# Reordering of the start-up loads, first normalisation and PE warm-up work ahead of the attention loop

A Trainium2 kernel in raw Bass, reviewed for correctness before it was run.

## The reference

~~~python
import numpy as np
import jax
import jax.numpy as jnp
def _softmax(x, axis=-1):
    return jax.nn.softmax(x, axis=axis)
def _gelu(x):
    return jax.nn.gelu(x, approximate=True)
def _silu(x):
    return jax.nn.silu(x)
def _sigmoid(x):
    return jax.nn.sigmoid(x)
def _layernorm(x, axis=-1, eps=1e-05):
    m = jnp.mean(x, axis=axis, keepdims=True)
    v = jnp.var(x, axis=axis, keepdims=True)
    return (x - m) / jnp.sqrt(v + eps)
def _scatter_add(tgt, idx, src, axis=0):
    return tgt.at[idx].add(src)
def _segment_sum(src, seg, n):
    return jax.ops.segment_sum(src, seg, n)
kernel_name = 'mk_hybrid_d1_jaxref_r8_9f1d19'
def setup_inputs(seed: int=0):
    np.random.seed(seed)
    _w = jnp.asarray
    def _L0_attn_a_setup():
        import jax, jax.numpy as jnp
        import numpy as np
        HIDDEN = 256
        HEADS = 16
        HEAD_DIM = HIDDEN // HEADS
        key = jax.random.key(seed)
        ks = jax.random.split(key, 9)
        B, S = (1, 512)
        scale = 1.0 / np.sqrt(HIDDEN)
        x = jax.random.normal(ks[0], (B, S, HIDDEN), dtype=jnp.float32)
        Wq = jax.random.normal(ks[1], (HIDDEN, HIDDEN), dtype=jnp.float32) * scale
        Wk = jax.random.normal(ks[2], (HIDDEN, HIDDEN), dtype=jnp.float32) * scale
        Wv = jax.random.normal(ks[3], (HIDDEN, HIDDEN), dtype=jnp.float32) * scale
        Wo = jax.random.normal(ks[4], (HIDDEN, HIDDEN), dtype=jnp.float32) * scale
        bq = jax.random.normal(ks[5], (HIDDEN,), dtype=jnp.float32) * 0.01
        bk = jax.random.normal(ks[6], (HIDDEN,), dtype=jnp.float32) * 0.01
        bv = jax.random.normal(ks[7], (HIDDEN,), dtype=jnp.float32) * 0.01
        bo = jax.random.normal(ks[8], (HIDDEN,), dtype=jnp.float32) * 0.01
        return {'x': x, 'Wq': Wq, 'bq': bq, 'Wk': Wk, 'bk': bk, 'Wv': Wv, 'bv': bv, 'Wo': Wo, 'bo': bo}
    _L0_attn_a_in = _L0_attn_a_setup()
    def _L0_attn_b_setup():
        import jax, jax.numpy as jnp
        import numpy as np
        DECAY = 0.95
        def smear(x, decay):
            a = jnp.full_like(x, decay)
            def combine(c1, c2):
                a1, b1 = c1
                a2, b2 = c2
                return (a1 * a2, a2 * b1 + b2)
            _, y = jax.lax.associative_scan(combine, (a, x), axis=1)
            return y
        key = jax.random.key(seed)
        ks = jax.random.split(key, 5)
        B, S, E, M = (4, 512, 256, 256)
        x = jax.random.normal(ks[0], (B, S, E), dtype=jnp.float32)
        s = 0.02
        Wv = jax.random.normal(ks[1], (E, M), dtype=jnp.float32) * s
        Wg = jax.random.normal(ks[2], (E, M), dtype=jnp.float32) * s
        bg = jnp.zeros((M,), dtype=jnp.float32)
        Wq = jax.random.normal(ks[3], (E, M), dtype=jnp.float32) * s
        bq = jnp.zeros((M,), dtype=jnp.float32)
        Wo = jax.random.normal(ks[4], (M, E), dtype=jnp.float32) * s
        return {'x': x, 'Wv': Wv, 'Wg': Wg, 'bg': bg, 'Wq': Wq, 'bq': bq, 'Wo': Wo}
    _L0_attn_b_in = _L0_attn_b_setup()
    def _L0_ffn_setup():
        import jax, jax.numpy as jnp
        import numpy as np
        B, S, D, H = (4, 256, 256, 1024)
        def fwht(x):
            orig_shape = x.shape
            n = orig_shape[-1]
            x = x.reshape(-1, n)
            h = 1
            while h < n:
                xb = x.reshape(-1, n // (2 * h), 2, h)
                a = xb[:, :, 0, :]
                b = xb[:, :, 1, :]
                x = jnp.stack([a + b, a - b], axis=2).reshape(-1, n)
                h *= 2
            scale = jnp.asarray(1.0 / np.sqrt(n), dtype=x.dtype)
            return (x * scale).reshape(orig_shape)
        key = jax.random.key(seed)
        kx, k1, k2, k3 = jax.random.split(key, 4)
        x = jax.random.normal(kx, (B, S, D), dtype=jnp.float32)
        W1 = jax.random.normal(k1, (H, D), dtype=jnp.float32) * (1.0 / np.sqrt(D))
        W2 = jax.random.normal(k2, (D, H), dtype=jnp.float32) * (1.0 / np.sqrt(H))
        W3 = jax.random.normal(k3, (H, D), dtype=jnp.float32) * (1.0 / np.sqrt(D))
        return {'x': x, 'W1': W1, 'W2': W2, 'W3': W3}
    _L0_ffn_in = _L0_ffn_setup()
    _d = {'L0_attn_a_x': _L0_attn_a_in['x'], 'L0_attn_a_Wq': _L0_attn_a_in['Wq'], 'L0_attn_a_bq': _L0_attn_a_in['bq'], 'L0_attn_a_Wk': _L0_attn_a_in['Wk'], 'L0_attn_a_bk': _L0_attn_a_in['bk'], 'L0_attn_a_Wv': _L0_attn_a_in['Wv'], 'L0_attn_a_bv': _L0_attn_a_in['bv'], 'L0_attn_a_Wo': _L0_attn_a_in['Wo'], 'L0_attn_a_bo': _L0_attn_a_in['bo'], 'L0_attn_b_Wv': _L0_attn_b_in['Wv'], 'L0_attn_b_Wg': _L0_attn_b_in['Wg'], 'L0_attn_b_bg': _L0_attn_b_in['bg'], 'L0_attn_b_Wq': _L0_attn_b_in['Wq'], 'L0_attn_b_bq': _L0_attn_b_in['bq'], 'L0_attn_b_Wo': _L0_attn_b_in['Wo'], 'L0_ffn_W1': _L0_ffn_in['W1'], 'L0_ffn_W2': _L0_ffn_in['W2'], 'L0_ffn_W3': _L0_ffn_in['W3']}
    _x0 = _d['L0_attn_a_x']
    _d['L0_attn_a_x'] = jax.random.normal(jax.random.fold_in(jax.random.key(seed), 1), (4, 512, 256), dtype=_x0.dtype)
    del _x0
    return _d
def reference(L0_attn_a_x, L0_attn_a_Wq, L0_attn_a_bq, L0_attn_a_Wk, L0_attn_a_bk, L0_attn_a_Wv, L0_attn_a_bv, L0_attn_a_Wo, L0_attn_a_bo, L0_attn_b_Wv, L0_attn_b_Wg, L0_attn_b_bg, L0_attn_b_Wq, L0_attn_b_bq, L0_attn_b_Wo, L0_ffn_W1, L0_ffn_W2, L0_ffn_W3):
    def _L0_attn_a_ref(x, Wq, bq, Wk, bk, Wv, bv, Wo, bo):
        import jax, jax.numpy as jnp
        import numpy as np
        HIDDEN = 256
        HEADS = 16
        HEAD_DIM = HIDDEN // HEADS
        B, S, D = x.shape
        H, Hd = (HEADS, HEAD_DIM)
        Q = (x @ Wq.T + bq).reshape(B, S, H, Hd).transpose(0, 2, 1, 3)
        K = (x @ Wk.T + bk).reshape(B, S, H, Hd).transpose(0, 2, 1, 3)
        V = (x @ Wv.T + bv).reshape(B, S, H, Hd).transpose(0, 2, 1, 3)
        scores = jnp.einsum('bhqd,bhkd->bhqk', Q, K) / jnp.sqrt(jnp.float32(Hd))
        attn = jax.nn.softmax(scores, axis=-1)
        out = jnp.einsum('bhqk,bhkd->bhqd', attn, V)
        out = out.transpose(0, 2, 1, 3).reshape(B, S, D)
        return out @ Wo.T + bo
    def _L0_attn_b_ref(x, Wv, Wg, bg, Wq, bq, Wo):
        import jax, jax.numpy as jnp
        import numpy as np
        DECAY = 0.95
        def smear(x, decay):
            a = jnp.full_like(x, decay)
            def combine(c1, c2):
                a1, b1 = c1
                a2, b2 = c2
                return (a1 * a2, a2 * b1 + b2)
            _, y = jax.lax.associative_scan(combine, (a, x), axis=1)
            return y
        scale = jnp.float32(np.sqrt(1.0 - DECAY))
        gate = jax.nn.sigmoid(jnp.einsum('bse,em->bsm', x, Wg) + bg)
        store = jnp.einsum('bse,em->bsm', x, Wv) * gate * scale
        mem = smear(store, DECAY)
        que = jax.nn.sigmoid(jnp.einsum('bse,em->bsm', x, Wq) + bq)
        load = mem * que * scale
        return jnp.einsum('bsm,me->bse', load, Wo)
    def _L0_ffn_ref(x, W1, W2, W3):
        import jax, jax.numpy as jnp
        import numpy as np
        B, S, D, H = (4, 256, 256, 1024)
        def fwht(x):
            orig_shape = x.shape
            n = orig_shape[-1]
            x = x.reshape(-1, n)
            h = 1
            while h < n:
                xb = x.reshape(-1, n // (2 * h), 2, h)
                a = xb[:, :, 0, :]
                b = xb[:, :, 1, :]
                x = jnp.stack([a + b, a - b], axis=2).reshape(-1, n)
                h *= 2
            scale = jnp.asarray(1.0 / np.sqrt(n), dtype=x.dtype)
            return (x * scale).reshape(orig_shape)
        up_gate = jnp.einsum('bsd,hd->bsh', x, W1)
        up_lin = jnp.einsum('bsd,hd->bsh', x, W3)
        hidden = jax.nn.silu(up_gate) * up_lin
        hidden = fwht(hidden)
        out = jnp.einsum('bsh,dh->bsd', hidden, W2)
        return out
    x = L0_attn_a_x
    x = x + _L0_attn_a_ref(_layernorm(x, axis=-1), L0_attn_a_Wq, L0_attn_a_bq, L0_attn_a_Wk, L0_attn_a_bk, L0_attn_a_Wv, L0_attn_a_bv, L0_attn_a_Wo, L0_attn_a_bo)
    x = x + _L0_ffn_ref(_layernorm(x, axis=-1), L0_ffn_W1, L0_ffn_W2, L0_ffn_W3)
    x = x + _L0_attn_b_ref(_layernorm(x, axis=-1), L0_attn_b_Wv, L0_attn_b_Wg, L0_attn_b_bg, L0_attn_b_Wq, L0_attn_b_bq, L0_attn_b_Wo)
    x = x + _L0_ffn_ref(_layernorm(x, axis=-1), L0_ffn_W1, L0_ffn_W2, L0_ffn_W3)
    return x
_drawn_inputs = setup_inputs
def setup_inputs(seed=0):
    import zlib
    import numpy as np
    out = dict(_drawn_inputs(seed))
    spreads = {'L0_attn_b_bg': (0.0, 0.8), 'L0_attn_b_bq': (0.0, 0.8)}
    factors = {'L0_attn_a_bq': 35.527,
     'L0_attn_a_bk': 64.0,
     'L0_attn_a_bv': 4.592,
     'L0_attn_a_bo': 4.596,
     'L0_attn_b_Wv': 8.0,
     'L0_attn_b_Wg': 8.0,
     'L0_attn_b_Wq': 8.0,
     'L0_attn_b_Wo': 8.0}
    for name, (base, spread) in spreads.items():
        noise = np.random.default_rng([zlib.crc32(name.encode()), seed]).standard_normal(out[name].shape)
        drawn = base * np.exp(spread * noise) if base else spread * noise
        out[name] = jnp.asarray(drawn.astype(out[name].dtype))
    for name, factor in factors.items():
        out[name] = (out[name] * factor).astype(out[name].dtype)
    return out
~~~

## The kernel before

This version passed the check below.

Parts that the change does not touch are left out, as marked.

~~~python
from contextlib import ExitStack
import concourse.bass as bass
from concourse import mybir
F32 = mybir.dt.float32
F32R = mybir.dt.float32r
ALU = mybir.AluOpType
ACT = mybir.ActivationFunctionType
AX = mybir.AxisListType
P = 128
BATCH, SEQ, D = 4, 512, 256
HEADS, HD = 16, 16
HID = 1024
TT = SEQ // P
KD = D // P
GROUPS = 4
GH = HEADS // GROUPS
PAIRS = HEADS // 2
FT = HID // P
STEPS = PAIRS * TT
LEAD = 13
LAST_GROUP = BATCH * GROUPS
LN_AT = (30, 0)
QK_AT = ((2, 4), (6, 8), (10, 12), (14, 16))
OUT_AT = ((18,), (22, 24))
V_AT = ((20,), (26, 28))
MAX_AT = 5
NORM_AT = (24, 19, 19)
STAT_AT = (18, 12, 12)
PLACE_AT = 29
SPLIT_AT = STEPS - LEAD
HALF = 64
KROWS, MROW = 3 * HD, 3 * HD
ROW_OF = ((0, 0, 1), (0, 1, 0))
LAG = 2
DMA = 16
EPS = 1e-5
DECAY = 0.95
HAD_AT = (4, 5, 6, 8)
FILL = 448
MSCALE = float((1.0 - DECAY) ** 0.5)
QI, KI = 0, 1
QDMAS = 6 * DMA
def build(nc, x, wq, wk, wv, wo, bqk_d, bv, bo, mv_, mg, mq, bgq_d, mo, w1, w2, w3, ident_d, had_d, out):
    ctx = ExitStack()
    with ctx:
        def sb(name, shape, dt=F32):
            return ctx.enter_context(nc.sbuf_tensor(name, shape, dt))
        def sem(name):
            return ctx.enter_context(nc.semaphore(name))
        X = sb("X", [P, BATCH * TT, D])
        XNs = sb("XNs", [P, TT, D])
        xf = sb("xf", [P, KD, SEQ])
        xTh = sb("xTh", [P, 2, KD, SEQ], F32R)
        xTl = sb("xTl", [P, 2, KD, SEQ], F32R)
        ring = sb("ring", [P, 2, 2, PAIRS, SEQ], F32R)
        PR = sb("PR", [P, 8, SEQ])
        Vp = sb("Vp", [P, TT, HEADS, 2 * HD])
        vst = sb("vst", [P, TT, D])
        qf = sb("qf", [P, 2, SEQ])
        qh = sb("qh", [P, 2, SEQ], F32R)
        ql = sb("ql", [P, 2, SEQ], F32R)
        OT = sb("OT", [P, SEQ // 32, 32])
        OTn = sb("OTn", [P, SEQ // 32, 32])
        AOf = sb("AOf", [P, SEQ])
        AOh = sb("AOh", [P, 4, SEQ], F32R)
        AOl = sb("AOl", [P, 4, SEQ], F32R)
        WAh = sb("WAh", [P, 3, KD, D], F32R)
        WAl = sb("WAl", [P, 3, KD, D], F32R)
        WOh = sb("WOh", [P, 2, D], F32R)
        WOl = sb("WOl", [P, 2, D], F32R)
        W2h = sb("W2h", [P, FT, D], F32R)
        W2l = sb("W2l", [P, FT, D], F32R)
        bqk = sb("bqk", [P, 4])
        bgq = sb("bgq", [P, 4])
        bvt = sb("bvt", [P, D])
        bot = sb("bot", [P, D])
        ident = sb("ident", [P, P])
        had = sb("had", [P, P])
        mxr = sb("mxr", [P, 2, 2, 2 * TT])
        ms = sb("ms", [P, 2, 2, 2 * TT])
        mT = sb("mT", [32, P])
        rec = sb("rec", [P, SEQ // 32])
        bst = sb("bst", [P, BATCH * TT, 6])
        mom = sb("mom", [P, BATCH * TT, 2])
        veps = sb("veps", [P, BATCH * TT])
        rstd = sb("rstd", [P, BATCH * TT])
        eps = sb("eps", [P, BATCH * TT])
        mhalf = sb("mhalf", [P, BATCH * TT])
        decay = sb("decay", [P, 1])
        spare = sb("spare", [P, 1])
        PS = ctx.enter_context(nc.psum_tensor("PS", [P, 8, SEQ], F32))
        KQ0, QK0 = 0, 3
        QK_BANK, V_BANK, HAD_BANK = (2, 6, 7, 0), (1, 2), (0, 1, 2, 6)
        OB, MB = PS[:, 6, :], PS[:, 7, :]
        wscr = nc.dram_tensor("weight_scratch", [3, P, KD * HID], F32, kind="Internal").ap()
        W_UP, W_LIN, W_MEM = range(3)
        def parts(slot):
            v = ring[:, :, :, :, :].rearrange("p u q a n -> p (u q a n)")
            n = KD * HID
            return v[:, 2 * slot * n:(2 * slot + 1) * n], v[:, (2 * slot + 1) * n:(2 * slot + 2) * n]
        def quarter(slot, i):
            return tuple(v[:, i * SEQ:(i + 1) * SEQ] for v in parts(slot))
        x_in = [sem(f"x_in{b}") for b in range(BATCH)]
        first_in = [sem(f"first_in{t}") for t in range(TT)]
        first_xns, wq_in, wk_in = (sem(n) for n in ("first_xns", "wq_in", "wk_in"))
        wv_in, wo_in, bias_in, ident_in, const_in, w2_in, ones_in = (
            sem(n) for n in ("wv_in", "wo_in", "bias_in", "ident_in", "const_in", "w2_in", "ones_in"))
        one_done, zero_done, vone_done, pool_init, whi_done, wlo_done, wol_done = (
            sem(n) for n in ("one_done", "zero_done", "vone_done", "pool_init", "whi_done", "wlo_done", "wol_done"))
        had_ready, fly_done, w2h_done, w2l_done = (
            sem(n) for n in ("had_ready", "fly_done", "w2h_done", "w2l_done"))
        bst_done, mom_done, veps_done, rstd_done, xns_ready, lnT_ready, x_f, x_hi, x_lo = (
            sem(n) for n in ("bst_done", "mom_done", "veps_done", "rstd_done", "xns_ready", "lnT_ready", "x_f", "x_hi",
                             "x_lo"))
        qk_ready, qk_f, qk_hi, qk_lo, v_ready, v_copied, vp_ready, bo_added = (
            sem(n) for n in ("qk_ready", "qk_f", "qk_hi", "qk_lo", "v_ready", "v_copied", "vp_ready", "bo_added"))
        ring_in = [sem(f"ring_in{n}") for n in range(4)]
        s1_ready, max_done, mh_done, ml_done, mps_ready, mt_ready, mrow_in = (
            sem(n) for n in ("s1_ready", "max_done", "mh_done", "ml_done", "mps_ready", "mt_ready", "mrow_in"))
        st_ready, exp_done, av_done, ot_done, rec_done, otn_done, aof_ready, aoh_done, aol_done, wo_ready, x_done = (
            sem(n) for n in ("st_ready", "exp_done", "av_done", "ot_done", "rec_done", "otn_done", "aof_ready",
                             "aoh_done", "aol_done", "wo_ready", "x_done"))
        scr_w = [sem(f"scr_w{g}") for g in range(3)]
        w_in = [sem(f"w_in{g}") for g in range(3)]
        lhi_done, llo_done, mem_hi, mem_lo = (sem(n) for n in ("lhi_done", "llo_done", "mem_hi", "mem_lo"))
        g_ready, u_ready, sg_done, hf_done, hh_done, hl_done, y_ready = (
            sem(n) for n in ("g_ready", "u_ready", "sg_done", "hf_done", "hh_done", "hl_done", "y_ready"))
        bg_ready, bq_ready, bv_ready, bsg_done, bsq_done, bst2_done, scan_done, load_done, lh_done, ll_done = (
            sem(n) for n in ("bg_ready", "bq_ready", "bv_ready", "bsg_done", "bsq_done", "bst2_done", "scan_done",
                             "load_done", "lh_done", "ll_done"))
        out_done = sem("out_done")
        def rows(qk, n_part, blk):
            return [slice(HALF * blk + i, HALF * blk + KROWS, 3) for i, p in enumerate(ROW_OF[qk]) if p == n_part]
        def by_half(v, raw):
            if raw:
                return v.rearrange("p (c k b) -> p c b k", b=2, k=HALF)
            return v.rearrange("p k (c n) -> p (k c) n", n=P).rearrange("p c (b k) -> p c b k", b=2)
        def split_tile(b, n, part):
            t, more = ((qh, AOh), (ql, AOl))[part]
            return more[:, n % 2, :] if b == 0 and n > 1 else t[:, n % 2, :]
        def ring_rows(b, n, part):
            mt, qk = n // 2, n % 2
            return [(ring[r, b % 2, qk, 4 * mt:4 * mt + 4, :].bitcast(F32),
                     split_tile(b, n, part)[HALF * blk:HALF * blk + HALF, :].bitcast(F32))
                    for blk in range(2) for r in rows(qk, part, blk)]
        def hadamard_part(j):
            return X[:, 2 * TT + 2 * j:2 * TT + 2 * j + 2, :].rearrange("p t n -> p (t n)")
        block = ctx.enter_context(nc.Block())
        @block.sync
        def _(sp):
            xv = x.rearrange("b (t p) d -> b p t d", p=P)
            for t in range(2):
                sp.dma_start(X[:, t, :], xv[0, :, t, :]).then_inc(first_in[t], DMA)
            sp.dma_start(qf[:, 0, :].rearrange("p (k n) -> p k n", k=KD),
                         wq.rearrange("(k p) n -> p k n", p=P)).then_inc(wq_in, DMA)
            sp.dma_start(ident[:, :], ident_d).then_inc(ident_in, DMA)
            sp.wait_ge(wq_in, DMA)
            sp.dma_start(had[:, :], had_d).then_inc(w2_in, DMA)
            sp.dma_start(PR[:, 0:4, :].rearrange("p a (u n) -> p (a u) n", n=D),
                         w2.rearrange("(f p) n -> p f n", p=P)).then_inc(w2_in, DMA)
            sp.wait_ge(one_done, 1)
            for u in range(2):
                for blk in range(2):
                    r = HALF * blk + MROW
                    sp.dma_start(ring[r:r + 2, u, KI, :, :].bitcast(F32),
                                 AOf[0:2, :].unsqueeze(1).broadcast_to([2, PAIRS, SEQ])).then_inc(ones_in, DMA)
            sp.dma_start(X[:, TT:2 * TT, :], xv[1, :, :, :]).then_inc(x_in[1], DMA)
            sp.dma_start(bvt[:, :], bv.partition_broadcast(P)).then_inc(const_in, DMA)
            sp.dma_start(bot[:, :], bo.partition_broadcast(P)).then_inc(const_in, DMA)
            sp.dma_start(bgq[:, :], bgq_d).then_inc(const_in, DMA)
            def ring_load(b, n):
                for part in range(2):
                    sp.wait_ge((qk_hi, qk_lo)[part], 4 * b + n + 1)
                    for args in ring_rows(b, n, part):
                        sp.dma_start(*args).then_inc(ring_in[n], DMA)
            def max_rows(S):
                b, g = S // GROUPS, S % GROUPS
                sp.wait_ge(mt_ready, S + 1)
                for blk in range(2):
                    r = HALF * blk + MROW
                    sp.dma_start(ring[r:r + 2, b % 2, QI, 2 * g:2 * g + 2, :].bitcast(F32),
                                 mT[16 * blk:16 * blk + 16, :]).then_inc(mrow_in, DMA)
            def weights_in(w):
                sp.wait_ge(scr_w[w], (4 if w == W_MEM else 1) * DMA)
                sp.dma_start(parts(w)[1].bitcast(F32), wscr[w, :, :]).then_inc(w_in[w], DMA)
            def layout(w, j, k, src):
                sp.dma_start(wscr[w, :, j * SEQ:(j + k) * SEQ].rearrange("p (k n) -> p k n", k=KD),
                             src.rearrange("(k p) n -> p k n", p=P)).then_inc(scr_w[w], DMA)
            ring_load(0, 0)
            for n in range(2):
                sp.wait_ge(ring_in[n], QDMAS)
            ring_load(0, 2)
            ring_load(0, 3)
            max_rows(0)
            for b in range(BATCH):
                for s in range(STEPS):
                    if b == 0 and s == 0:
                        layout(W_UP, 0, 4, w1)
                        layout(W_LIN, 0, 4, w3)
                    if b == 0 and s == 9:
                        sp.wait_ge(w2l_done, FT // 2)
                        for c in range(2, BATCH):
                            sp.dma_start(X[:, c * TT:(c + 1) * TT, :], xv[c, :, :, :]).then_inc(x_in[c], DMA)
                    if b == BATCH - 1 and s == 0:
                        sp.wait_ge(st_ready, 2 * STEPS * b)
                        weights_in(W_UP)
                        weights_in(W_LIN)
                    if s % 8 == MAX_AT:
                        S = (STEPS * b + s + LEAD) // 8 - 1
                        if S < LAST_GROUP:
                            max_rows(S)
                    if b == 0 and s == 24:
                        for j, src in enumerate((mv_, mg, mq, mo)):
                            layout(W_MEM, j, 1, src)
                    if b < BATCH - 1:
                        for n in range(4):
                            if s == QK_AT[n][-1] + 2:
                                ring_load(b + 1, n)
            sp.wait_ge(st_ready, 2 * STEPS * BATCH)
            weights_in(W_MEM)
            ov = out.rearrange("b (t p) d -> b p t d", p=P)
            for c in range(BATCH):
                for half in range(2):
                    sp.wait_ge(x_done, 2 * (3 * BATCH + c) + half + 1)
                    sp.dma_start(ov[c, :, 2 * half:2 * half + 2, :], X[:, c * TT + 2 * half:c * TT + 2 * half + 2, :])\
                        .then_inc(out_done, DMA)
            sp.wait_ge(out_done, 2 * DMA * BATCH)
        @block.tensor
        def _(pe):
# ... lines 230 to 279 left out
                mm(PS[:, QK0 + i % 3, :], ring[r:r + KROWS, b % 2, QI, p, t * P:(t + 1) * P],
                   ring[r:r + KROWS, b % 2, KI, p, :], True, True).then_inc(s1_ready, 1)
            def score_kq(K, h):
                b, S, i = K // STEPS, K // 8, K % 8
                kt, p = i // 2, 2 * (S % GROUPS) + i % 2
                j, r = 2 * K + h, HALF * h
                mm(PS[:, KQ0 + j % 3, :], ring[r:r + MROW + 2, b % 2, KI, p, kt * P:(kt + 1) * P],
                   ring[r:r + MROW + 2, b % 2, QI, p, :], True, True).then_inc(st_ready, 1)
            def wait_qk(U, h):
                if U % 16 == 0 and h == 0:
                    b, mt = U // STEPS, U % STEPS // 16
                    pe.wait_ge(ring_in[2 * mt], QDMAS * (b + 1))
                    pe.wait_ge(ring_in[2 * mt + 1], QDMAS * (b + 1))
                if 2 * U + h >= 3:
                    pe.wait_ge(max_done, 2 * U + h - 2)
            def wait_kq(K, h):
                if K % 8 == 0 and h == 0:
                    pe.wait_ge(mrow_in, 2 * DMA * (K // 8 + 1))
                if K == 0 and h == 0:
                    pe.wait_ge(ones_in, 4 * DMA)
                if 2 * K + h >= 3:
                    pe.wait_ge(exp_done, 2 * K + h - 2)
            def weigh_values(a):
                S, kt = a // 4, a % 4
                g = S % GROUPS
                pe.wait_ge(exp_done, 4 * a + 4)
                if kt == 0:
                    pe.wait_ge(vp_ready, S + 1)
                    if S:
                        pe.wait_ge(ot_done, S)
                for j in range(GH):
                    last = mm(OB[32 * j:32 * j + 32, :], Vp[:, kt, GH * g + j, :], PR[:, (4 * a + j) % 8, :],
                              kt == 0, kt == TT - 1)
                last.then_inc(av_done, 1)
            def keep_busy(count, bank, n):
                for _ in range(count):
                    mm(bank[:, 0:n], AOf[:, 0:P], AOf[:, 0:n], True, True)
            pe.wait_ge(one_done, 1)
            keep_busy(7, MB, SEQ)
            pe.wait_ge(ident_in, DMA)
            for t in range(TT):
                pe.wait_ge(first_xns, t + 1)
                for dt in range(KD):
                    last = nc.tensor.transpose(PS[:, dt, t * P:(t + 1) * P], XNs[:, t, dt * P:(dt + 1) * P], ident[:, :])
                    if t == TT - 1:
                        last.then_inc(lnT_ready, 1)
                if t < TT - 1:
                    keep_busy(1, MB, P)
            keep_busy(1, MB, SEQ)
            for n in range(4):
                if n < 2:
                    pe.wait_ge(wlo_done, n + 1)
                project_qk(0, n, range(6), PS[:, QK_BANK[n], :])
            pe.wait_ge(wlo_done, 3)
            for half in range(2):
                if half:
                    pe.wait_ge(qk_lo, 1)
                for part in range(2):
                    project_v(0, half, part, PS[:, V_BANK[half], :])
            keep_busy(6, PS[:, 5, :], SEQ)
            pe.wait_ge(qk_hi, 4)
            pe.wait_ge(qk_lo, 4)
            for U in range(LEAD):
                for h in range(2):
                    wait_qk(U, h)
                    score_qk(U, h)
                if U == 4:
                    pe.wait_ge(fly_done, 3)
                    pe.wait_ge(v_copied, 2)
                if U in HAD_AT:
                    j = HAD_AT.index(U)
                    mm(PS[:, HAD_BANK[j], :], had[:, :], PR[:, 4 + j, :], True, True).then_inc(had_ready, 1)
                elif U < 8:
                    keep_busy(1, MB, FILL)
                elif U == LEAD - 2:
                    pe.wait_ge(xns_ready, 1)
                    pe.wait_ge(mt_ready, 1)
                    ln_transpose(0, MB)
                else:
                    pe.wait_ge(w2h_done, 3)
                    keep_busy(1, PS[:, 2, :], FILL)
                if U == 8:
                    pe.wait_ge(ml_done, 1)
                    nc.tensor.transpose(MB[0:32, 0:P], ms[:, :, :, :].rearrange("p a b k -> p (a b k)"), ident[:, :])\
                        .then_inc(mps_ready, 1)
            pe.wait_ge(w2h_done, FT // 2)
            def shared_bank(K, b, s):
                more, turned = b < BATCH - 1, K + LEAD
                if s == LN_AT[0] and more:
                    pe.wait_ge(xns_ready, b + 2)
                    pe.wait_ge(mt_ready, turned // 8)
                    ln_transpose(0, MB)
                if s == LN_AT[1]:
                    pe.wait_ge(x_f, 2 * b + 1)
                    ln_transpose(1, MB)
                if s % 8 == MAX_AT:
                    S = turned // 8 - 1
                    if S < LAST_GROUP:
                        pe.wait_ge(ml_done, S + 1)
                        pe.wait_ge(mt_ready, S)
                        if s // 8 == 0 and more:
                            pe.wait_ge(qk_f, 4 * b + 1)
                        elif s // 8 == 0:
                            pe.wait_ge(x_f, 2 * (b + 1))
                        elif s // 8 == 1 and more:
                            pe.wait_ge(qk_f, 4 * b + 3)
                        elif s // 8 == 2 and more:
                            pe.wait_ge(v_copied, 2 * (b + 1) + 1)
                        elif s // 8 == 2:
                            pe.wait_ge(x_done, 2 * b - 1)
                        elif more:
                            pe.wait_ge(v_copied, 2 * (b + 2))
                        nc.tensor.transpose(MB[0:32, 0:P], ms[:, :, :, :].rearrange("p a b k -> p (a b k)"),
                                            ident[:, :]).then_inc(mps_ready, 1)
                for n in range(4):
                    if s in QK_AT[n] and more:
                        if s == QK_AT[n][0]:
                            if n == 0:
                                pe.wait_ge(x_f, 2 * (b + 1))
# ... lines 399 to 546 left out
        def _(act):
# ... lines 548 to 560 left out
            def qk_split(b, n):
                act.wait_ge(qk_f, 4 * (b - 1) + n + 1)
                act.wait_ge(ring_in[(n + 2) % 4], QDMAS * (b + (n > 1)))
                hi(qh[:, n % 2, :], qf[:, n % 2, :]).then_inc(qk_hi, 1)
            def v_evacuate(b, half, bank=MB):
# ... lines 566 to 584 left out
            for i in range(2):
                act.wait_ge((wq_in, wk_in)[i], DMA)
                hi(by_half(WAh[:, i, :, :], False), by_half(qf[:, i, :], True)).then_inc(whi_done, 1)
            act.wait_ge(wv_in, DMA)
# ... lines 589 to 593 left out
            for n in range(4):
# ... lines 595 to 597 left out
                if n == 1:
                    for part, ready in ((0, qk_hi), (1, qk_lo)):
                        act.wait_ge(ready, 2)
                        for args in ring_rows(0, 1, part):
                            act.dma_start(*args).then_inc(ring_in[1], DMA)
            for half in range(2):
                v_evacuate(0, half, PS[:, V_BANK[half], :])
            for n in range(2):
                act.wait_ge(ring_in[n], QDMAS)
            for e in range(2):
                for j in range(GH):
# ... lines 609 to 675 left out
            def mem_chunk(n, par):
# ... lines 677 to 680 left out
                def gate(m):
                    sigmoid(PR[:, m, :], PS[:, 3 * m + 1, :], bgq[:, m:m + 1], bg_ready, m, bsg_done)
                def query(m):
                    sigmoid(PR[:, 2 + m, :], PS[:, 3 * m + 2, :], bgq[:, 2 + m:3 + m], bq_ready, m, bsq_done)
                def load_hi(m):
                    act.wait_ge(load_done, KD * c0 + m + 1)
# ... lines 687 to 689 left out
                gate(1)
                load_hi(0)
                for dt in range(KD):
                    ln_evacuate(n + BATCH + 1, dt, PS[:, 6 + dt, :])
                for dt in range(KD):
                    ln_hi(n + BATCH + 1, dt, 1 - par)
                query(1)
                load_hi(1)
            act.wait_ge(const_in, 3 * DMA)
            for c in range(BATCH):
                ffn_chunk(c, c, c % 2, False)
            for c in range(BATCH):
                mem_chunk(BATCH + c, c % 2)
            for c in range(BATCH):
                ffn_chunk(2 * BATCH + c, BATCH + c, c % 2, c == BATCH - 1)
        @block.vector
        def _(dve):
            def pause():
                nc.vector.memset(spare[:, :], 0.0)
            def tile_statistics(x_tile, column):
                return nc.vector.bn_stats(bst[:, column, :], X[:, x_tile, :])
            def moments(n0, count, n):
                dve.wait_ge(bst_done, n)
                pause()
                for t in range(count):
                    last = nc.vector.bn_aggr(mom[:, n0 + t, :], bst[:, n0 + t, :])
                last.then_inc(mom_done, 1)
            def statistics(X0, n0, count, n):
                for t in range(count):
                    last = tile_statistics(X0 + t, n0 + t)
                last.then_inc(bst_done, 1)
                moments(n0, count, n)
            def normalise_tile(x_tile, column, t):
                return nc.vector.tensor_scalar(XNs[:, t, :], X[:, x_tile, :], mom[:, column:column + 1, 0],
                                               rstd[:, column:column + 1], ALU.subtract, ALU.mult)
            def normalise(X0, n0, L):
                if L:
                    dve.wait_ge(lnT_ready, 2 * L)
                for t in range(TT):
                    last = normalise_tile(X0 + t, n0 + t, t)
                last.then_inc(xns_ready, 1)
            def lo(dst, src, h):
                return nc.vector.tensor_tensor(dst, src, h.bitcast(F32), ALU.subtract)
            def row_max(U, h):
                S, p, t = U // 8, U // TT % 2, U % TT
                i, blk = 2 * U + h, 1 - h
                dve.wait_ge(s1_ready, i + 1)
                if U % 8 == 0 and h == 0 and S >= 2:
                    dve.wait_ge(ml_done, S - 1)
                nc.vector.tensor_reduce(mxr[:, S % 2, blk, TT * p + t:TT * p + t + 1], PS[:, QK0 + i % 3, :], AX.X,
                                        ALU.max, negate=True).then_inc(max_done, 1)
            nc.vector.memset(AOf[:, :], 1.0).then_inc(one_done, 1)
            nc.vector.memset(OTn[:, :, :], 0.0).then_inc(zero_done, 1)
            nc.vector.memset(decay[:, :], DECAY)
            for t in range(TT):
                dve.wait_ge(first_in[t], DMA)
                last = tile_statistics(t, t)
            last.then_inc(bst_done, 1)
            moments(0, TT, 1)
            for i in range(2):
                dve.wait_ge(whi_done, i + 1)
                lo(by_half(WAl[:, i, :, :], False), by_half(qf[:, i, :], True), by_half(WAh[:, i, :, :], False))\
                    .then_inc(wlo_done, 1)
                if i == 0:
                    dve.wait_ge(rstd_done, 1)
                    for t in range(TT):
                        normalise_tile(t, t, t).then_inc(first_xns, 1)
            for dt in range(KD):
                dve.wait_ge(x_hi, dt + 1)
                lo(xTl[:, 0, dt, :], PS[:, dt, :], xTh[:, 0, dt, :]).then_inc(x_lo, 1)
            dve.wait_ge(whi_done, 3)
            lo(WAl[:, 2, :, :].rearrange("p k n -> p (k n)"), xf[:, 0, :],
               WAh[:, 2, :, :].rearrange("p k n -> p (k n)")).then_inc(wlo_done, 1)
            dve.wait_ge(bias_in, 2 * DMA)
            for n in range(4):
                if n == 2:
                    dve.wait_ge(x_in[1], DMA)
                    statistics(TT, TT, TT, 2)
                dve.wait_ge(qk_hi, n + 1)
                nc.vector.scalar_tensor_tensor(split_tile(0, n, 1), PS[:, QK_BANK[n], :], bqk[:, n:n + 1],
                                               split_tile(0, n, 0).bitcast(F32), ALU.add, ALU.subtract)\
                    .then_inc(qk_lo, 1)
            for U in range(LEAD):
                for h in range(2):
                    row_max(U, h)
            def transpose_out(S):
                dve.wait_ge(av_done, 4 * S + 4)
                if S:
                    dve.wait_ge(otn_done, S)
                else:
                    dve.wait_ge(wol_done, 1)
                nc.vector.transpose(OT[:, :, :].rearrange("p a c -> p (a c)"), OB).then_inc(ot_done, 1)
            def reciprocal_sum(S):
                dve.wait_ge(ot_done, S + 1)
                nc.vector.reciprocal(rec[:, :], OT[:, :, HD]).then_inc(rec_done, 1)
            def transpose_back(S):
                dve.wait_ge(otn_done, S + 1)
                if S > 1:
                    dve.wait_ge(aol_done, S // 2)
                nc.vector.transpose(AOf[:, :], OTn[:, :, :].rearrange("p a c -> p (a c)")).then_inc(aof_ready, 1)
            def add_attention(b, half, bank=MB):
                dve.wait_ge(wo_ready, 2 * b + half + 1)
                dve.wait_ge(bo_added, b + 1)
                v = X[:, TT * b + 2 * half:TT * b + 2 * half + 2, :].rearrange("p t n -> p (t n)")
                nc.vector.tensor_tensor(v, v, bank, ALU.add).then_inc(x_done, 1)
            def w_split_hi(w, i):
                if i == 0:
                    dve.wait_ge(w_in[w], DMA)
                h, raw = quarter(w, i)
                nc.vector.tensor_copy(h, raw.bitcast(F32)).then_inc(lhi_done, 1)
            for K in range(STEPS * BATCH):
                b, s = K // STEPS, K % STEPS
                for h in range(2):
                    if K + LEAD < STEPS * BATCH:
                        row_max(K + LEAD, h)
                    if b and h == 0:
                        for half in range(2):
                            if s == OUT_AT[half][-1] + 1:
                                add_attention(b - 1, half)
                S = K // 8 - 1
                if S >= 0:
                    if s % 8 == 1:
                        transpose_out(S)
                    if s % 8 == 2:
                        reciprocal_sum(S)
                    if s % 8 == 4 and S % 2:
# ... lines 816 to 818 left out
                if b < BATCH - 1 and STAT_AT[b] <= s < STAT_AT[b] + 4:
                    t, c = s - STAT_AT[b], (b + 2) % BATCH
                    if t == 0 and c:
                        dve.wait_ge(x_in[c], DMA)
                    elif t == 0:
                        dve.wait_ge(x_done, 2)
# ... lines 825 to 831 left out
            S = LAST_GROUP - 1
# ... lines 833 to 837 left out
            def ffn_chunk(n, f0, c4, X0, last, split_mem=False, prepared=False):
                for f in range(FT):
# ... lines 840 to 852 left out
                    if f == 3 and not last:
                        dve.wait_ge(rstd_done, n + 6)
                        normalise(X0, 0, n + BATCH + 1)
                    if split_mem and f == 5:
# ... lines 857 to 868 left out
            def mem_chunk(n, c4, X0, X1):
                c0 = n - BATCH
                for m in range(KD):
# ... lines 872 to 876 left out
                    dve.wait_ge(bst2_done, KD * c0 + m + 1)
                    nc.vector.tensor_tensor_scan(mem, decay[:, 0:1].broadcast_to([P, SEQ]), store, 0.0, ALU.mult, ALU.add)\
                        .then_inc(scan_done, 1)
                    if m == 0:
                        dve.wait_ge(rstd_done, n + 6)
                        normalise(X0, 0, n + BATCH + 1)
                    dve.wait_ge(scan_done, KD * c0 + m + 1)
# ... lines 884 to 902 left out
        def _(pool):
            def reciprocal_deviation(n0, count, n):
                pool.wait_ge(mom_done, n)
                nc.gpsimd.tensor_tensor(veps[:, n0:n0 + count], mom[:, n0:n0 + count, 1], eps[:, n0:n0 + count], ALU.add)\
                    .then_inc(veps_done, 1)
                pool.wait_ge(veps_done, n)
                nc.gpsimd.tensor_tensor(rstd[:, n0:n0 + count], veps[:, n0:n0 + count], mhalf[:, n0:n0 + count], ALU.pow)\
                    .then_inc(rstd_done, 1)
            def lo(dst, src, h):
                return nc.gpsimd.tensor_tensor(dst, src, h.bitcast(F32), ALU.subtract)
            def normalise_tile(x_tile, column, t):
                return nc.gpsimd.tensor_scalar(XNs[:, t, :], X[:, x_tile, :], mom[:, column:column + 1, 0],
                                               rstd[:, column:column + 1], ALU.subtract, ALU.mult)
# ... lines 916 to 929 left out
            def place_values(b, g):
# ... lines 931 to 934 left out
                nc.gpsimd.tensor_tensor(Vp[:, :, GH * g:GH * (g + 1), 0:HD],
                                        vst[:, :, cs].rearrange("p t (h c) -> p t h c", c=HD),
                                        bvt[:, cs].rearrange("p (h c) -> p h c", c=HD).unsqueeze(1)
                                        .broadcast_to([P, TT, GH, HD]), ALU.add).then_inc(vp_ready, 1)
            def divide(S):
# ... lines 940 to 943 left out
                nc.gpsimd.tensor_tensor(OTn[:, :, c:c + HD], OT[:, :, 0:HD],
                                        rec[:, :].unsqueeze(2).broadcast_to([P, SEQ // 32, HD]), ALU.mult)\
                    .then_inc(otn_done, 1)
            def output_lo(n):
                pool.wait_ge(aoh_done, n)
                lo(AOl[:, 2 + (n - 1) % 2, :], AOf[:, :], AOh[:, 2 + (n - 1) % 2, :]).then_inc(aol_done, 1)
            def add_bo(b):
                pool.wait_ge(*((xns_ready, b) if b else (first_xns, TT)))
                v = X[:, TT * b:TT * (b + 1), :]
                nc.gpsimd.tensor_tensor(v, v, bot[:, :].unsqueeze(1).broadcast_to([P, TT, D]), ALU.add).then_inc(bo_added, 1)
            nc.gpsimd.memset(mhalf[:, :], -0.5)
            nc.gpsimd.memset(eps[:, :], EPS).then_inc(pool_init, 1)
# ... lines 956 to 958 left out
            reciprocal_deviation(0, TT, 1)
            pool.wait_ge(w2_in, 2 * DMA)
            for st in range(3):
                r = 1 << st
# ... lines 963 to 969 left out
                nc.gpsimd.tensor_tensor(dst[:, :, 1, :], src[:, :, 0, :], src[:, :, 1, :], ALU.subtract).then_inc(fly_done, 1)
            pool.wait_ge(const_in, 3 * DMA)
            pool.wait_ge(vone_done, 1)
            for g in range(GROUPS):
                place_values(0, g)
            pool.wait_ge(rstd_done, 2)
            pool.wait_ge(lnT_ready, 2)
            for t in range(TT):
                last = normalise_tile(TT + t, TT + t, t)
            last.then_inc(xns_ready, 1)
            split_max(0)
# ... lines 981 to 985 left out
            for K in range(STEPS * BATCH):
# ... lines 987 to 1014 left out
                if b < BATCH - 1 and NORM_AT[b] <= s < NORM_AT[b] + TT:
                    t, c = s - NORM_AT[b], (b + 2) % BATCH
                    if t == 0:
                        pool.wait_ge(rstd_done, (3, 4, 5)[b])
                        pool.wait_ge(lnT_ready, 2 * (b + 2))
                    done = normalise_tile(TT * c + t, TT * c + t, t)
                    if t == TT - 1:
                        done.then_inc(xns_ready, 1)
# ... lines 1023 to 1037 left out
def kernel(**inputs):
# ... lines 1039 to 1046 left out
    bqk = np.stack([a["attn_a_bq"][order].reshape(KD, P), a["attn_a_bk"][order].reshape(KD, P)], 1).reshape(2 * KD, P).T
    bgq = np.concatenate([a["attn_b_bg"].reshape(KD, P), a["attn_b_bq"].reshape(KD, P)]).T
    had = np.ones((1, 1), np.float32)
    while had.shape[0] < P:
        had = np.block([[had, had], [had, -had]])
    arrays = {
        "x": a["attn_a_x"], "wq": a["attn_a_Wq"].T[:, order], "wk": a["attn_a_Wk"].T[:, order],
        "wv": a["attn_a_Wv"].T, "wo": wo.reshape(GROUPS, P, D), "bqk_d": bqk, "bgq_d": bgq, "bv": a["attn_a_bv"], "bo": a["attn_a_bo"],
        "mv_": a["attn_b_Wv"], "mg": a["attn_b_Wg"], "mq": a["attn_b_Wq"], "mo": a["attn_b_Wo"], "w1": a["ffn_W1"].T, "w2": a["ffn_W2"].T,
        "w3": a["ffn_W3"].T, "ident_d": np.eye(P, dtype=np.float32), "had_d": had.astype(np.float32),
    }
    arrays = {k: np.ascontiguousarray(v) for k, v in arrays.items()}
    nc = bacc.Bacc("TRN2", target_bir_lowering=False, num_devices=1)
    args = {k: nc.dram_tensor(f"in_{k}", v.shape, mb.dt.from_np(v.dtype), kind="ExternalInput").ap()
            for k, v in arrays.items()}
    args["out"] = nc.dram_tensor("out_0", [BATCH, SEQ, D], F32, kind="ExternalOutput").ap()
# ... lines 1063 to 1066 left out
~~~

## The change

The change shortens the start of the kernel. SP issues the `w2`, Hadamard, second-batch and bias loads without first waiting for `wq` or for the vector memset. DVE normalises the first four tiles before it forms the low parts of the weights. PE's filler matmuls before the first scores are paced by the arrival of the ring rows instead of running as one block of six, and the later filler is narrowed to 384 columns.

~~~diff
--- before.py
+++ after.py
@@ -35,9 +35,9 @@
 DMA = 16
 EPS = 1e-5
 DECAY = 0.95
 HAD_AT = (4, 5, 6, 8)
-FILL = 448
+FILL = 384
 MSCALE = float((1.0 - DECAY) ** 0.5)
 QI, KI = 0, 1
 QDMAS = 6 * DMA
 def build(nc, x, wq, wk, wv, wo, bqk_d, bv, bo, mv_, mg, mq, bgq_d, mo, w1, w2, w3, ident_d, had_d, out):
@@ -153,22 +153,21 @@
                 sp.dma_start(X[:, t, :], xv[0, :, t, :]).then_inc(first_in[t], DMA)
             sp.dma_start(qf[:, 0, :].rearrange("p (k n) -> p k n", k=KD),
                          wq.rearrange("(k p) n -> p k n", p=P)).then_inc(wq_in, DMA)
             sp.dma_start(ident[:, :], ident_d).then_inc(ident_in, DMA)
-            sp.wait_ge(wq_in, DMA)
-            sp.dma_start(had[:, :], had_d).then_inc(w2_in, DMA)
             sp.dma_start(PR[:, 0:4, :].rearrange("p a (u n) -> p (a u) n", n=D),
                          w2.rearrange("(f p) n -> p f n", p=P)).then_inc(w2_in, DMA)
+            sp.dma_start(had[:, :], had_d).then_inc(w2_in, DMA)
+            sp.dma_start(X[:, TT:2 * TT, :], xv[1, :, :, :]).then_inc(x_in[1], DMA)
+            sp.dma_start(bvt[:, :], bv.partition_broadcast(P)).then_inc(const_in, DMA)
+            sp.dma_start(bot[:, :], bo.partition_broadcast(P)).then_inc(const_in, DMA)
+            sp.dma_start(bgq[:, :], bgq_d).then_inc(const_in, DMA)
             sp.wait_ge(one_done, 1)
             for u in range(2):
                 for blk in range(2):
                     r = HALF * blk + MROW
                     sp.dma_start(ring[r:r + 2, u, KI, :, :].bitcast(F32),
                                  AOf[0:2, :].unsqueeze(1).broadcast_to([2, PAIRS, SEQ])).then_inc(ones_in, DMA)
-            sp.dma_start(X[:, TT:2 * TT, :], xv[1, :, :, :]).then_inc(x_in[1], DMA)
-            sp.dma_start(bvt[:, :], bv.partition_broadcast(P)).then_inc(const_in, DMA)
-            sp.dma_start(bot[:, :], bo.partition_broadcast(P)).then_inc(const_in, DMA)
-            sp.dma_start(bgq[:, :], bgq_d).then_inc(const_in, DMA)
             def ring_load(b, n):
                 for part in range(2):
                     sp.wait_ge((qk_hi, qk_lo)[part], 4 * b + n + 1)
                     for args in ring_rows(b, n, part):
@@ -335,9 +334,11 @@
                 if half:
                     pe.wait_ge(qk_lo, 1)
                 for part in range(2):
                     project_v(0, half, part, PS[:, V_BANK[half], :])
-            keep_busy(6, PS[:, 5, :], SEQ)
+            for n, landed, count in ((0, 4, 2), (0, 6, 2), (1, 4, 1)):
+                pe.wait_ge(ring_in[n], landed * DMA)
+                keep_busy(count, PS[:, 5, :], SEQ)
             pe.wait_ge(qk_hi, 4)
             pe.wait_ge(qk_lo, 4)
             for U in range(LEAD):
                 for h in range(2):
@@ -745,16 +746,15 @@
                 dve.wait_ge(first_in[t], DMA)
                 last = tile_statistics(t, t)
             last.then_inc(bst_done, 1)
             moments(0, TT, 1)
+            dve.wait_ge(rstd_done, 1)
+            for t in range(TT):
+                normalise_tile(t, t, t).then_inc(first_xns, 1)
             for i in range(2):
                 dve.wait_ge(whi_done, i + 1)
                 lo(by_half(WAl[:, i, :, :], False), by_half(qf[:, i, :], True), by_half(WAh[:, i, :, :], False))\
                     .then_inc(wlo_done, 1)
-                if i == 0:
-                    dve.wait_ge(rstd_done, 1)
-                    for t in range(TT):
-                        normalise_tile(t, t, t).then_inc(first_xns, 1)
             for dt in range(KD):
                 dve.wait_ge(x_hi, dt + 1)
                 lo(xTl[:, 0, dt, :], PS[:, dt, :], xTh[:, 0, dt, :]).then_inc(x_lo, 1)
             dve.wait_ge(whi_done, 3)
~~~

## The check

The check is the build for the chip, then a run in the instruction-level simulator with its race detector on. The run must end, and the outputs must be finite and agree with the reference within bounds. The ways it can end:

A. it passes
B. a data race: two accesses to the same memory (SBUF, PSUM or DRAM) that nothing orders, a PSUM bank conflict among them
C. a semaphore race: a wait that different increments can meet, or an increment or clear that is not ordered with a wait and can change what the wait sees
D. deadlock or hang: instructions wait on each other for ever, whether the build finds the cycle, the simulator stops, or the run times out
E. NaN or inf turns up in an output or on the way
F. wrong values: finite, but they differ from the reference by more than the check allows
G. a read of memory that was never written or still holds another tile's data, or an access out of bounds
H. the build refuses the kernel: no space, an operand or instruction that the hardware rules do not allow, or a check of the builder such as low-precision accumulation
I. the chip stops the program with an error

## The review, before the run

**Pacing waits on `ring_in` (least trusted).** The new loop waits on `ring_in[0] >= 64`, then `ring_in[0] >= 96`, then `ring_in[1] >= 64`.

The number of increments follows from `ring_rows`. For n = 0, `ROW_OF[0] = (0, 0, 1)` gives two high rows and one low row per half. That is four high DMAs and two low DMAs, all with `.then_inc(ring_in[n], DMA)`. For n = 1, `(0, 1, 0)` again gives four and two, issued from ACT. Each semaphore therefore ends batch 0 at 6 × 16 = 96.

The value 96 needs all six, so that wait is exact. The next increments of `ring_in[0]` belong to batch 1 and are issued during the main loop, after PE has passed this point.

The value 64 is meant to say that the four high DMAs have landed. `ring_load` issues the low DMAs after `sp.wait_ge((qk_hi, qk_lo)[part], ...)`. That orders them after the vector subtraction, not after the high DMAs have completed. All six may be in flight together, so three high and one low, or two and two, also reach 64. The ACT loop for n = 1 has the same form.

The Trainium skill's DMA page says that completion is not FIFO per issuing engine. It also says that an intermediate count does not tell which transfers landed.

The waits only pace filler that writes bank 5. `wait_qk` later demands `QDMAS * (b + 1)` before ring data is read, so the data is safe and values would be right. A detector that judges the wait itself will still find it ambiguous.

In the visible old code, DMA waits ask for the full count of everything issued so far. Examples are `w2_in` at 2, `const_in` at 3, `ones_in` at 4 and `ring_in` at multiples of `QDMAS`. Loads consumed separately have separate semaphores (`first_in[t]`, `x_in[b]`, `scr_w[g]`). The `mrow_in` waits are staged, but PE has passed the wait for S (K = 8S) before the transpose that releases the rows of S + 1.

**Deadlock.** `ring_load(0, 0)` needs `qk_hi` and `qk_lo` at 1; the ACT loads need both at 2. These depend on `project_qk` for n = 0 and 1, which PE issues before the new waits. SP's remaining wait is `one_done`, DVE's first memset. No cycle found.

**SP reorder.** `w2` goes to `PR[:, 0:4]` and `had_d` to `had`; Pool still waits for `w2_in` at 32, so their order is free. `X[:, TT:2 * TT, :]` is read after `x_in[1]`, and the three biases after `const_in` at 48. The old `one_done` wait ordered nothing for these targets. The ones rows, which read `AOf`, still follow it. Dropping `sp.wait_ge(wq_in, DMA)` loses no edge, because ACT waits for `wq_in` itself before reading `qf`.

**DVE reorder.** `moments` increments `mom_done`, Pool computes `rstd`, and DVE waits for `rstd_done` at 1 before `normalise_tile`. That chain also covers the same-engine read of `mom`. `X` is covered by `first_in[t]`. `first_xns` still reaches 4 and `wlo_done` still reaches 1, 2, 3 in order. PE waits for both separately, so nothing needs the old relative order. A Pool wait on `wlo_done` ahead of `reciprocal_deviation(0, TT, 1)` would deadlock, but nothing shown suggests one.

**PSUM and filler.** Bank 5 is written by PE alone until `score_qk` uses it at i = 2, as before. 384 fp32 columns fit a bank, and `AOf` was filled by the memset. The filler results are overwritten, so numerics do not change.

**Build and uninitialised reads.** Apart from the filler's 384 columns, no new shapes, dtypes, tensors or instruction kinds appear, and every moved load keeps its consumer's wait.

The main doubt is whether the detector treats DMAs of one issuing queue as completing in order. If it does, 64 is unambiguous and the version passes. The old code's separate semaphores for loads issued back to back on SP suggest otherwise.

Chances: A 19%, B 3%, C 73%, D 2%, E 0.5%, F 1%, G 0.5%, H 0.5%, I 0.5%.

Forecast: C.

## The result

The version failed with a semaphore race.

~~~text
SemaphoreRace: PE (I-355) waits for semaphore $146 ring_in0 >= 64, which can be met by SP (I-68) (incremented it to 16), SP (I-69) (incremented it to 32), SP (I-70) (incremented it to 48), SP (I-71) (incremented it to 64) and also by SP (I-70) (incremented it to 48), SP (I-71) (incremented it to 64), SP (I-73) (incremented it to 80), SP (I-74) (incremented it to 96): on hardware the wait may pass after either.
~~~

## The repair

A later version passed the same check. Against the failing version:

~~~diff
--- before.py
+++ after.py
@@ -329,21 +329,21 @@
                 if n < 2:
                     pe.wait_ge(wlo_done, n + 1)
                 project_qk(0, n, range(6), PS[:, QK_BANK[n], :])
             pe.wait_ge(wlo_done, 3)
             for half in range(2):
                 if half:
                     pe.wait_ge(qk_lo, 1)
                 for part in range(2):
                     project_v(0, half, part, PS[:, V_BANK[half], :])
-            for n, landed, count in ((0, 4, 2), (0, 6, 2), (1, 4, 1)):
-                pe.wait_ge(ring_in[n], landed * DMA)
-                keep_busy(count, PS[:, 5, :], SEQ)
+            keep_busy(2, PS[:, 5, :], SEQ)
+            pe.wait_ge(ring_in[0], QDMAS)
+            keep_busy(3, PS[:, 5, :], SEQ)
             pe.wait_ge(qk_hi, 4)
             pe.wait_ge(qk_lo, 4)
             for U in range(LEAD):
                 for h in range(2):
                     wait_qk(U, h)
                     score_qk(U, h)
                 if U == 4:
                     pe.wait_ge(fly_done, 3)
                     pe.wait_ge(v_copied, 2)
~~~

## Why

**The fault.** The lines are in PE's new filler loop: `for n, landed, count in ((0, 4, 2), (0, 6, 2), (1, 4, 1)):` followed by `pe.wait_ge(ring_in[n], landed * DMA)`. Its first trip waits for `ring_in[0]` to reach 4 × 16 = 64.

Six DMAs increment that semaphore for batch 0. `ROW_OF[0] = (0, 0, 1)` gives `rows` two high slices and one low slice for each of the two halves. `ring_load(0, 0)` therefore issues four high DMAs and two low ones, and each ends in `.then_inc(ring_in[n], DMA)`. The full count is `QDMAS`, or 96.

The only wait between the two parts is `sp.wait_ge((qk_hi, qk_lo)[part], 4 * b + n + 1)`. For the low part this waits on DVE's subtraction, not on the arrival of the high DMAs. No wait on `ring_in[0]` stands between the first DMA and the sixth, so all six can be in flight together.

Any four of the six completions then bring the semaphore to 64. The message shows two such sets. One is I-68 to I-71. The other is I-70, I-71, I-73 and I-74. The numbering fits four high DMAs followed by two low ones, so the second set holds two high and two low. The wait was meant to say that the four high parts had landed, and the value 64 does not say that.

**The repair.** It removes the tuple loop. PE now runs `keep_busy(2, PS[:, 5, :], SEQ)`, then waits with `pe.wait_ge(ring_in[0], QDMAS)`, then runs `keep_busy(3, PS[:, 5, :], SEQ)`.

At 96 only one set of increments can meet the wait, namely all six. The next increments come from `ring_load(1, 0)`. That call needs `qk_hi` at 5, which depends on batch 1's projection. PE issues that projection in the main loop, after this wait. The wait for 96 was already the loop's second trip, and it survives unchanged in meaning.

This is a cure and not a silencing: the ambiguous wait is gone and the one left has a single meaning.

The repair also drops the third trip, `ring_in[1] >= 64`. `ring_rows(0, 1, part)` again gives four high and two low DMAs, issued by ACT with only `qk_hi` and `qk_lo` waits between them. By the same arithmetic that wait was ambiguous too. The message names only `ring_in0`, so no report for `ring_in[1]` was seen.

The filler counts have nothing to do with the fault. There were 2 + 2 + 1 = 5 matmuls, and now there are 2 + 3 = 5. Their output in bank 5 carries no data.

The narrower `FILL`, the moved SP loads, the dropped wait on `wq_in` and DVE's earlier normalisation all stay in the version that passed, so none of them breaks the check.

**Not settled.** No run of a version with only the first trip removed is shown. The outputs of the failing version were not shown, so its values can only be argued from the code.

## On a chip

On a chip the wait could pass with some high rows still missing, since the Trainium skill's DMA page says that an intermediate semaphore count does not tell which bytes have landed. Going by the code, the harm would be mistimed filler and no wrong data, because `wait_qk` demands `QDMAS * (b + 1)` on `ring_in` before any score reads the ring. No chip run is shown.

## The review in hindsight

The review was right and named the exact wait. The deciding step was to count six DMAs on `ring_in[0]` from `ROW_OF` and then ask what orders the two low ones after the four high ones. It saw that `sp.wait_ge((qk_hi, qk_lo)[part], ...)` "orders them after the vector subtraction, not after the high DMAs have completed", and listed "two and two" as a way to reach 64. The second set in the message, read by its numbering, is of that kind.

It also did not let the harmless use of the wait decide the matter. It noted that the waits only pace filler and that values would be right, and still held the wait itself to be ambiguous. Its main doubt was whether the detector takes DMAs of one issuing queue to complete in order. The message answers it: both sets are SP's own DMAs.

## What to carry to other kernels

When a wait is added on a DMA semaphore, count every DMA that may be in flight on it, and accept a value below that total only if something earlier, such as a wait, has already fixed which DMAs can supply it. Issue order on one engine does not fix it, and neither does a wait, between two issues, on compute that did not itself wait for the first DMA. If a part of the loads must be seen earlier, give that part its own semaphore, or wait for the full count as the repair does. A wait that only paces filler is held to the same rule.
